# A change to a kernel

A Trainium2 kernel in Tile for eight cores. Each change is traced through the code before it is run; then its result is given, and at the end why.

## The reference

~~~python
import numpy as np
import jax
import jax.numpy as jnp
def _softmax(x, axis=-1):
    return jax.nn.softmax(x, axis=axis)
def _gelu(x):
    return jax.nn.gelu(x, approximate=True)
def _silu(x):
    return jax.nn.silu(x)
def _sigmoid(x):
    return jax.nn.sigmoid(x)
def _layernorm(x, axis=-1, eps=1e-05):
    m = jnp.mean(x, axis=axis, keepdims=True)
    v = jnp.var(x, axis=axis, keepdims=True)
    return (x - m) / jnp.sqrt(v + eps)
def _scatter_add(tgt, idx, src, axis=0):
    return tgt.at[idx].add(src)
def _segment_sum(src, seg, n):
    return jax.ops.segment_sum(src, seg, n)
kernel_name = 'mk_adj_preln_d1_adj_r2_4c57ce'
def setup_float32(seed: int=0):
    np.random.seed(seed)
    _w = jnp.asarray
    def _rec_inputs():
        import jax
        import jax.numpy as jnp
        _gk = jax.random.key(0)
        x = -0.0005207 + 1.001 * jax.random.normal(jax.random.fold_in(_gk, 1), (4096, 128), jnp.float32)
        _a = jax.random.bernoulli(jax.random.fold_in(_gk, 2), 0.00390625, (4096, 4096))
        _a = jnp.logical_or(_a, jnp.eye(4096, dtype=bool))
        _af = _a.astype(jnp.float32)
        _af = _af * jax.random.uniform(jax.random.fold_in(_gk, 3), (4096, 4096), jnp.float32, 0.05, 1)
        adj = _af
        return (x, adj)
    x, adj = _rec_inputs()
    def _L0_gnn_setup():
        import jax, jax.numpy as jnp
        import numpy as np
        N = 4096
        D = 128
        L = 3
        def _cxin_conv(x, a, eps, W, b):
            ax = a @ x
            h = ax + (1.0 + eps[0]) * ax
            for i in range(L):
                h = jax.nn.relu(h @ W[i].T + b[i])
            return h
        key = jax.random.key(0)
        ks = jax.random.split(key, 8)
        s = 1.0 / np.sqrt(D)
        return {'x1': jax.random.normal(ks[0], (N, D), jnp.float32), 'x2': jax.random.normal(ks[1], (N, D), jnp.float32), 'G1': jax.random.uniform(ks[2], (N, N), jnp.float32), 'G2': jax.random.uniform(ks[3], (N, N), jnp.float32), 'eps1': jnp.zeros((1,), jnp.float32), 'eps2': jnp.zeros((1,), jnp.float32), 'W1': jax.random.normal(ks[4], (L, D, D), jnp.float32) * s, 'b1': jnp.zeros((L, D), jnp.float32), 'W2': jax.random.normal(ks[5], (L, D, D), jnp.float32) * s, 'b2': jnp.zeros((L, D), jnp.float32), 'Wm': jax.random.normal(ks[6], (D, 2 * D), jnp.float32) * (1.0 / np.sqrt(2 * D)), 'bm': jnp.zeros((D,), jnp.float32)}
    _L0_gnn_all = _L0_gnn_setup()
    _L0_gnn_in = {k: v for k, v in _L0_gnn_all.items() if k in ('x2', 'eps1', 'eps2', 'W1', 'b1', 'W2', 'b2', 'Wm', 'bm')}
    del _L0_gnn_all
    return {'x': x, 'adj': adj, 'L0_gnn_x2': _L0_gnn_in['x2'], 'L0_gnn_eps1': _L0_gnn_in['eps1'], 'L0_gnn_eps2': _L0_gnn_in['eps2'], 'L0_gnn_W1': _L0_gnn_in['W1'], 'L0_gnn_b1': _L0_gnn_in['b1'], 'L0_gnn_W2': _L0_gnn_in['W2'], 'L0_gnn_b2': _L0_gnn_in['b2'], 'L0_gnn_Wm': _L0_gnn_in['Wm'], 'L0_gnn_bm': _L0_gnn_in['bm']}
def reference_float32(x, adj, L0_gnn_x2, L0_gnn_eps1, L0_gnn_eps2, L0_gnn_W1, L0_gnn_b1, L0_gnn_W2, L0_gnn_b2, L0_gnn_Wm, L0_gnn_bm):
    import jax
    import jax.numpy as jnp
    def _L0_gnn_ref(x1, x2, G1, G2, eps1, eps2, W1, b1, W2, b2, Wm, bm):
        import jax, jax.numpy as jnp
        import numpy as np
        N = 4096
        D = 128
        L = 3
        def _cxin_conv(x, a, eps, W, b):
            ax = a @ x
            h = ax + (1.0 + eps[0]) * ax
            for i in range(L):
                h = jax.nn.relu(h @ W[i].T + b[i])
            return h
        out1 = _cxin_conv(x1, G1, eps1, W1, b1)
        out2 = _cxin_conv(x2, G2, eps2, W2, b2)
        merged = jnp.concatenate((out1, out2), axis=1)
        return merged @ Wm.T + bm
    h = jnp.maximum(_layernorm(x, axis=-1), 0.0)
    x = x + _L0_gnn_ref(h, L0_gnn_x2, adj, adj, L0_gnn_eps1, L0_gnn_eps2, L0_gnn_W1, L0_gnn_b1, L0_gnn_W2, L0_gnn_b2, L0_gnn_Wm, L0_gnn_bm)
    return x
_drawn_inputs = setup_float32
def setup_float32(seed=0):
    import zlib
    import numpy as np
    out = dict(_drawn_inputs(seed))
    spreads = {'L0_gnn_b1': (0.0, 0.301), 'L0_gnn_b2': (0.0, 0.302), 'L0_gnn_bm': (0.0, 0.1)}
    factors = {}
    for name, (base, spread) in spreads.items():
        noise = np.random.default_rng([zlib.crc32(name.encode()), seed]).standard_normal(out[name].shape)
        drawn = base * np.exp(spread * noise) if base else spread * noise
        out[name] = jnp.asarray(drawn.astype(out[name].dtype))
    for name, factor in factors.items():
        out[name] = (out[name] * factor).astype(out[name].dtype)
    return out
def setup_inputs():
    return {k: jnp.asarray(v).astype(jnp.bfloat16) for k, v in setup_float32(0).items()}
def reference(**inputs):
    out = reference_float32(**{k: v.astype(jnp.float32) for k, v in inputs.items()})
    return jax.tree.map(lambda v: v.astype(jnp.bfloat16), out)
~~~

## The kernel

This version passes the check below.

~~~python
from concourse import mybir
import concourse.bass as bass
from concourse.kernels.custom_comms.operand import get_peer_info
from concourse.libnrt import PhysicalAddress, logical_to_physical_core_id
from concourse.masks import make_identity
BF16 = mybir.dt.bfloat16
F32 = mybir.dt.float32
ACTF = mybir.ActivationFunctionType
ALU = mybir.AluOpType
N, D, P = 4096, 128, 128
R = N // 8
IT = R // 32
NCH = 4
CJ = N // NCH
QJ = CJ // 4
ROWS = CJ // P
NB = ROWS // 2
H = R // 2
def core_at(arm, logical):
    return PhysicalAddress.from_phys(logical_to_physical_core_id(logical, arm.node_id_4), node_id=arm.node_id_4)
def input_shard_spec():
    ax = ("core_a", "core_b", "hbm")
    return {"adj": (ax, None)}
def kernel(tc, ins, outs):
    nc = tc.nc
    x, adj, x2 = ins["x"], ins["adj"], ins["L0_gnn_x2"]
    W = [ins["L0_gnn_W1"], ins["L0_gnn_W2"]]
    Bv = [ins["L0_gnn_b1"], ins["L0_gnn_b2"]]
    EPS = [ins["L0_gnn_eps1"], ins["L0_gnn_eps2"]]
    Wm, bm = ins["L0_gnn_Wm"], ins["L0_gnn_bm"]
    out = outs[0]
    pid = nc.sync.partition_id()
    import contextlib
    with contextlib.ExitStack() as st:
        pool = st.enter_context(tc.sbuf_pool(name="sbuf", bufs=1))
        psacc = st.enter_context(tc.psum_pool(name="psacc", bufs=1))
        psw = st.enter_context(tc.psum_pool(name="psw", bufs=4))
        every = pool.tile([P, 8, 4 * D], BF16, name="every")
        ident = pool.tile([P, P], BF16, name="ident")
        make_identity(nc, ident[:])
        adj_sb, x_sb, x2_sb = [], [], []
        for k in range(NCH):
            at = pool.tile([P, IT, QJ], BF16, name=f"adj{k}")
            xt = pool.tile([P, ROWS, D], BF16, name=f"x{k}")
            x2t = pool.tile([P, ROWS, D], BF16, name=f"x2{k}")
            nc.sync.dma_start(out=xt[:], in_=x[k * CJ:(k + 1) * CJ, :].rearrange("(p s) f -> p s f", p=P))
            nc.sync.dma_start(out=x2t[:], in_=x2[k * CJ:(k + 1) * CJ, :].rearrange("(p s) f -> p s f", p=P))
            for a in range(4):
                c0 = k * CJ + a * QJ
                nc.sync.dma_start(out=at[32 * a:32 * a + 32, :, :],
                                  in_=adj[:, c0:c0 + QJ].rearrange("(t r) j -> r t j", r=32))
            adj_sb.append(at); x_sb.append(xt); x2_sb.append(x2t)
        w_sb = pool.tile([P, 8, D], BF16, name="w_sb")
        for b in range(2):
            nc.gpsimd.dma_start(out=w_sb[:, 3 * b:3 * b + 3, :], in_=W[b][:, :, :].rearrange("l o d -> o l d"))
        nc.gpsimd.dma_start(out=w_sb[:, 6:8, :], in_=Wm[:, :].rearrange("o (t d) -> o t d", t=2))
        bcol = pool.tile([P, 2, 3], BF16, name="bcol")
        with nc.allow_non_contiguous_dma(reason="small bias columns"):
            for b in range(2):
                nc.gpsimd.dma_start(out=bcol[:, b, :], in_=Bv[b][:, :].rearrange("l d -> d l"))
        bf = pool.tile([P, 2, 3], F32, name="bf")
        nc.gpsimd.tensor_copy(bf[:], bcol[:])
        epsb = pool.tile([P, 2], BF16, name="epsb")
        for b in range(2):
            nc.gpsimd.dma_start(out=epsb[:, b:b + 1], in_=EPS[b][:].unsqueeze(0).to_broadcast([P, 1]))
        sc = pool.tile([P, 2], F32, name="sc")
        nc.gpsimd.tensor_scalar(sc[:], epsb[:], 2.0, None, op0=ALU.add)
        bmb = pool.tile([P, D], BF16, name="bmb")
        nc.gpsimd.dma_start(out=bmb[:], in_=bm[:].unsqueeze(0).to_broadcast([P, D]))
        xr = pool.tile([P, 4, D], BF16, name="xr")
        nc.sync.dma_start(out=xr[:].rearrange("p (h q) f -> p h (q f)", h=2), in_=x[bass.ds(pid * R, R), :].rearrange("(h p q) f -> p h (q f)", h=2, q=2))
        res = pool.tile([P, 4, D], F32, name="res")
        nc.gpsimd.tensor_tensor(out=res[:], in0=xr[:], in1=bmb[:].unsqueeze(1).to_broadcast([P, 4, D]), op=ALU.add)
        wT = pool.tile([P, 8, D], BF16, name="wT")
        for m in range(8):
            pt = psw.tile([P, D], BF16, name="pt", tag="w")
            nc.tensor.transpose(pt[:], w_sb[:, m, :], ident[:])
            nc.scalar.copy(out=wT[:, m, :], in_=pt[:])
        acc = [[psacc.tile([P, H], F32, name=f"acc{b}{h}") for h in range(2)] for b in range(2)]
        nc.gpsimd.memset(every[:], 0.0)
        epst = pool.tile([P, 1], F32, name="epst")
        nc.gpsimd.memset(epst[:], 1e-5)
        for k in range(NCH):
            aT = pool.tile([P, NB, R, 2], BF16, name=f"aT{k}")
            a32 = adj_sb[k][:].bitcast(F32)
            o32 = aT[:].rearrange("p b n t -> p (b n t)").bitcast(F32).rearrange("p (b n) -> p b n", b=NB)
            for b in range(NB):
                src = a32.rearrange("p t (c b) -> p t c b", b=NB)[:, :, :, b]
                nc.vector.transpose(o32[:, b, :].rearrange("p (t r) -> p t r", t=IT), src)
            stt = pool.tile([P, ROWS // 2, 6], F32, name=f"st{k}")
            for s in range(ROWS // 2):
                nc.vector.bn_stats(out=stt[:, s, :], in_=x_sb[k][:, 2 * s:2 * s + 2, :].rearrange("p s f -> p f s"))
            v = stt[:].rearrange("p s (t c) -> p (s t) c", t=2)
            rstd = pool.tile([P, ROWS], F32, name=f"rstd{k}")
            nc.scalar.activation(rstd[:], v[:, :, 2], ACTF.Sqrt, bias=epst[:], scale=1.0 / D)
            nc.vector.reciprocal(rstd[:], rstd[:])
            nb = pool.tile([P, ROWS], F32, name=f"nb{k}")
            nc.vector.scalar_tensor_tensor(out=nb[:], in0=v[:, :, 1], scalar=-1.0, in1=rstd[:], op0=ALU.mult, op1=ALU.mult)
            h = pool.tile([P, ROWS, D], BF16, name=f"h{k}")
            for s in range(ROWS):
                nc.scalar.activation(h[:, s, :], x_sb[k][:, s, :], ACTF.Relu, bias=nb[:, s:s + 1], scale=rstd[:, s:s + 1])
            for br, src in ((1, x2_sb[k]), (0, h)):
                for s in range(ROWS):
                    for hf in range(2):
                        nc.tensor.matmul(acc[br][hf][:], src[:, s, :],
                                         aT[:, s // 2, hf * H:(hf + 1) * H, s % 2],
                                         start=(k == 0 and s == 0), stop=(k == NCH - 1 and s == ROWS - 1))
        mine = pool.tile([P, 4, D], BF16, name="mine")
        for hf in range(2):
            cur = []
            for br in range(2):
                t = pool.tile([P, H], BF16, name=f"ax{br}{hf}")
                if br == 0:
                    nc.scalar.activation(t[:], acc[br][hf][:], ACTF.Copy, scale=sc[:, br:br + 1])
                else:
                    nc.vector.tensor_scalar(t[:], acc[br][hf][:], sc[:, br:br + 1], None, op0=ALU.mult)
                cur.append(t)
            for l in range(3):
                nxt = []
                for br in range(2):
                    pm = psw.tile([P, H], F32, name="pm", tag="w")
                    nc.tensor.matmul(pm[:], wT[:, 3 * br + l, :], cur[br][:], start=True, stop=True)
                    t = pool.tile([P, H], BF16, name=f"h{br}{hf}{l}")
                    if br == 0:
                        nc.scalar.activation(t[:], pm[:], ACTF.Relu, bias=bf[:, br, l:l + 1])
                    else:
                        nc.vector.tensor_scalar(t[:], pm[:], bf[:, br, l:l + 1], 0.0, op0=ALU.add, op1=ALU.max)
                    nxt.append(t)
                cur = nxt
            for q in range(2):
                po = psw.tile([P, D], F32, name="po", tag="w")
                for br in range(2):
                    nc.tensor.matmul(po[:], cur[br][:].rearrange("f (p q) -> f p q", q=2)[:, :, q], wT[:, 6 + br, :], start=(br == 0), stop=(br == 1))
                nc.vector.tensor_tensor(out=mine[:, 2 * hf + q, :], in0=po[:], in1=res[:, 2 * hf + q, :], op=ALU.add)
        for t in range(2):
            pass
        nc.sync.dma_start(out=out[0:R, :].rearrange("(h p q) f -> p h q f", h=2, q=2), in_=mine[:].rearrange("p (h q) f -> p h q f", h=2))
        with tc.collective(replica_groups=[list(range(8))], shared_outs=[every[:]], sems=1) as cc:
            (recv,) = cc.sems
            for arm in tc.SwitchCoreId([mybir.EngineType.Pool]):
                rank = arm.logical % 8
                root = arm.logical - rank
                peers = [core_at(arm, root + r) for r in range(8)]
                if rank:
                    to = get_peer_info(arm.pa, peers[0])
                    cc.remote_dma(every[:, rank, :], mine[:].rearrange("p t f -> p (t f)"), remote_sem=recv,
                                  pid=to.peer_pid, routing_id=to.peer_routing_id, dma_engine_mask=to.peer_dma_mask)
                else:
                    cc.wait_entry_barrier(synchronizes=[every[:]])
                    inc = sum(get_peer_info(peers[r], peers[0]).peer_dma_mask.bit_count() for r in range(1, 8))
                    cc.wait_inc(recv, inc, acquire=[every[:]])
        nc.sync.dma_start(out=out[R:, :].rearrange("(c h p q) f -> p (c h) (q f)", c=7, h=2, q=2),
                          in_=every[:, 1:, :].rearrange("p c (h z) -> p (c h) z", h=2))
~~~

## The check

Each version is built for the chip and then run in the instruction-level simulator with its race detector on. The run must end, and the outputs must be finite and agree with the reference within bounds. A version can fail by a data race, a semaphore race, a deadlock, NaN or inf, wrong values, a read of memory that it has not written, or a refusal by the build. The simulator fills memory that was never written with NaN and refuses most reads of bytes that still belong to an earlier tile. Tile gives a tile its slot at its first write; tiles of one tag take their slots in the order in which the code first writes them, while other ready work may be reordered; a deadlock over slots is found when the kernel is built.

## Change 1, to the kernel above

~~~diff
--- before.py
+++ after.py
@@ -1,3 +1,4 @@
+import contextlib
 from concourse import mybir
 import concourse.bass as bass
 from concourse.kernels.custom_comms.operand import get_peer_info
@@ -7,20 +8,22 @@
 F32 = mybir.dt.float32
 ACTF = mybir.ActivationFunctionType
 ALU = mybir.AluOpType
+ENG = mybir.EngineType
 N, D, P = 4096, 128, 128
 R = N // 8
-IT = R // 32
 NCH = 4
 CJ = N // NCH
 QJ = CJ // 4
-ROWS = CJ // P
-NB = ROWS // 2
-H = R // 2
+S = CJ // P
+NB = S // 2
+PIECES = [(0, 256), (256, 128), (384, 128)]
+PARTS = [(0, 384), (384, 128)]
+WARM = 4
+def input_shard_spec():
+    return {"adj": (("core_a", "core_b", "hbm"), None)}
 def core_at(arm, logical):
-    return PhysicalAddress.from_phys(logical_to_physical_core_id(logical, arm.node_id_4), node_id=arm.node_id_4)
-def input_shard_spec():
-    ax = ("core_a", "core_b", "hbm")
-    return {"adj": (ax, None)}
+    return PhysicalAddress.from_phys(
+        logical_to_physical_core_id(logical, arm.node_id_4), node_id=arm.node_id_4)
 def kernel(tc, ins, outs):
     nc = tc.nc
     x, adj, x2 = ins["x"], ins["adj"], ins["L0_gnn_x2"]
@@ -29,125 +32,240 @@
     EPS = [ins["L0_gnn_eps1"], ins["L0_gnn_eps2"]]
     Wm, bm = ins["L0_gnn_Wm"], ins["L0_gnn_bm"]
     out = outs[0]
-    pid = nc.sync.partition_id()
-    import contextlib
     with contextlib.ExitStack() as st:
         pool = st.enter_context(tc.sbuf_pool(name="sbuf", bufs=1))
         psacc = st.enter_context(tc.psum_pool(name="psacc", bufs=1))
         psw = st.enter_context(tc.psum_pool(name="psw", bufs=4))
-        every = pool.tile([P, 8, 4 * D], BF16, name="every")
+        every = pool.tile([P, 8, 4, D], BF16, name="every")
+        mine = pool.tile([P, 4, D], BF16, name="mine")
+        zero = pool.tile([P, 512], BF16, name="zero")
         ident = pool.tile([P, P], BF16, name="ident")
+        epst = pool.tile([P, 1], F32, name="epst")
+        nc.gpsimd.memset(epst[:], 1e-5)
+        nc.gpsimd.memset(zero[:], 0.0)
         make_identity(nc, ident[:])
-        adj_sb, x_sb, x2_sb = [], [], []
-        for k in range(NCH):
-            at = pool.tile([P, IT, QJ], BF16, name=f"adj{k}")
-            xt = pool.tile([P, ROWS, D], BF16, name=f"x{k}")
-            x2t = pool.tile([P, ROWS, D], BF16, name=f"x2{k}")
-            nc.sync.dma_start(out=xt[:], in_=x[k * CJ:(k + 1) * CJ, :].rearrange("(p s) f -> p s f", p=P))
-            nc.sync.dma_start(out=x2t[:], in_=x2[k * CJ:(k + 1) * CJ, :].rearrange("(p s) f -> p s f", p=P))
+        nc.gpsimd.memset(every[:], 0.0)
+        coll = st.enter_context(tc.collective(
+            replica_groups=[list(range(8))], shared_outs=[every[:]], sems=len(PARTS)))
+        xt = [pool.tile([P, S, D], BF16, name=f"x{k}") for k in range(NCH)]
+        x2t = [pool.tile([P, S, D], BF16, name=f"xx{k}") for k in range(NCH)]
+        ht = [pool.tile([P, S, D], BF16, name=f"h{k}") for k in range(NCH)]
+        at = [[pool.tile([P, n // 32, QJ], BF16, name=f"adj{k}_{i}") for i, (_, n) in enumerate(PIECES)]
+              for k in range(NCH)]
+        aT = [[pool.tile([P, NB, n, 2], BF16, name=f"aT{k}_{i}") for i, (_, n) in enumerate(PIECES)]
+              for k in range(NCH)]
+        w_sb = pool.tile([P, 8, D], BF16, name="w_sb")
+        wT = pool.tile([P, 8, D], BF16, name="wT")
+        bcol = pool.tile([P, 2, 3], BF16, name="bcol")
+        bf = pool.tile([P, 2, 3], F32, name="bf")
+        epsb = pool.tile([P, 2], BF16, name="epsb")
+        sc = pool.tile([P, 2], F32, name="sc")
+        bmb = pool.tile([P, D], BF16, name="bmb")
+        xr = pool.tile([P, 4, D], BF16, name="xr")
+        res = pool.tile([P, 4, D], F32, name="res")
+        scr = pool.tile([P, 1], F32, name="scr")
+        acc = [[psacc.tile([P, n], F32, name=f"acc{b}{i}") for i, (_, n) in enumerate(PARTS)] for b in range(2)]
+        def load_x(dst, src, k):
+            nc.sync.dma_start(out=dst[k][:], in_=src[k * CJ:(k + 1) * CJ, :].rearrange("(p s) f -> p s f", p=P))
+        def load_adj(k, i):
+            r0, n = PIECES[i]
             for a in range(4):
                 c0 = k * CJ + a * QJ
-                nc.sync.dma_start(out=at[32 * a:32 * a + 32, :, :],
-                                  in_=adj[:, c0:c0 + QJ].rearrange("(t r) j -> r t j", r=32))
-            adj_sb.append(at); x_sb.append(xt); x2_sb.append(x2t)
-        w_sb = pool.tile([P, 8, D], BF16, name="w_sb")
-        for b in range(2):
-            nc.gpsimd.dma_start(out=w_sb[:, 3 * b:3 * b + 3, :], in_=W[b][:, :, :].rearrange("l o d -> o l d"))
-        nc.gpsimd.dma_start(out=w_sb[:, 6:8, :], in_=Wm[:, :].rearrange("o (t d) -> o t d", t=2))
-        bcol = pool.tile([P, 2, 3], BF16, name="bcol")
+                nc.sync.dma_start(out=at[k][i][32 * a:32 * a + 32, :, :],
+                                  in_=adj[r0:r0 + n, c0:c0 + QJ].rearrange("(t r) j -> r t j", r=32))
+        def load_small():
+            for b in range(2):
+                nc.sync.dma_start(out=w_sb[:, 3 * b:3 * b + 3, :], in_=W[b][:, :, :].rearrange("l o d -> o l d"))
+            nc.sync.dma_start(out=w_sb[:, 6:8, :], in_=Wm[:, :].rearrange("o (t d) -> o t d", t=2))
+            pid = nc.sync.partition_id()
+            for r0, n in PARTS:
+                q = n // P
+                nc.sync.dma_start(out=xr[:, r0 // P:r0 // P + q, :],
+                                  in_=x[bass.ds(pid * R + r0, n), :].rearrange("(p q) f -> p q f", q=q))
         with nc.allow_non_contiguous_dma(reason="small bias columns"):
             for b in range(2):
                 nc.gpsimd.dma_start(out=bcol[:, b, :], in_=Bv[b][:, :].rearrange("l d -> d l"))
-        bf = pool.tile([P, 2, 3], F32, name="bf")
-        nc.gpsimd.tensor_copy(bf[:], bcol[:])
-        epsb = pool.tile([P, 2], BF16, name="epsb")
         for b in range(2):
             nc.gpsimd.dma_start(out=epsb[:, b:b + 1], in_=EPS[b][:].unsqueeze(0).to_broadcast([P, 1]))
-        sc = pool.tile([P, 2], F32, name="sc")
+        nc.gpsimd.dma_start(out=bmb[:], in_=bm[:].unsqueeze(0).to_broadcast([P, D]))
+        nc.gpsimd.tensor_copy(bf[:], bcol[:])
         nc.gpsimd.tensor_scalar(sc[:], epsb[:], 2.0, None, op0=ALU.add)
-        bmb = pool.tile([P, D], BF16, name="bmb")
-        nc.gpsimd.dma_start(out=bmb[:], in_=bm[:].unsqueeze(0).to_broadcast([P, D]))
-        xr = pool.tile([P, 4, D], BF16, name="xr")
-        nc.sync.dma_start(out=xr[:].rearrange("p (h q) f -> p h (q f)", h=2), in_=x[bass.ds(pid * R, R), :].rearrange("(h p q) f -> p h (q f)", h=2, q=2))
-        res = pool.tile([P, 4, D], F32, name="res")
-        nc.gpsimd.tensor_tensor(out=res[:], in0=xr[:], in1=bmb[:].unsqueeze(1).to_broadcast([P, 4, D]), op=ALU.add)
-        wT = pool.tile([P, 8, D], BF16, name="wT")
-        for m in range(8):
-            pt = psw.tile([P, D], BF16, name="pt", tag="w")
-            nc.tensor.transpose(pt[:], w_sb[:, m, :], ident[:])
-            nc.scalar.copy(out=wT[:, m, :], in_=pt[:])
-        acc = [[psacc.tile([P, H], F32, name=f"acc{b}{h}") for h in range(2)] for b in range(2)]
-        nc.gpsimd.memset(every[:], 0.0)
-        epst = pool.tile([P, 1], F32, name="epst")
-        nc.gpsimd.memset(epst[:], 1e-5)
-        for k in range(NCH):
-            aT = pool.tile([P, NB, R, 2], BF16, name=f"aT{k}")
-            a32 = adj_sb[k][:].bitcast(F32)
-            o32 = aT[:].rearrange("p b n t -> p (b n t)").bitcast(F32).rearrange("p (b n) -> p b n", b=NB)
+        def transposes(k, i):
+            r0, n = PIECES[i]
+            a32 = at[k][i][:].bitcast(F32).rearrange("p t (c b) -> p t c b", b=NB)
+            o32 = aT[k][i][:].rearrange("p b n t -> p (b n t)").bitcast(F32).rearrange("p (b t r) -> p b t r", b=NB, r=32)
             for b in range(NB):
-                src = a32.rearrange("p t (c b) -> p t c b", b=NB)[:, :, :, b]
-                nc.vector.transpose(o32[:, b, :].rearrange("p (t r) -> p t r", t=IT), src)
-            stt = pool.tile([P, ROWS // 2, 6], F32, name=f"st{k}")
-            for s in range(ROWS // 2):
-                nc.vector.bn_stats(out=stt[:, s, :], in_=x_sb[k][:, 2 * s:2 * s + 2, :].rearrange("p s f -> p f s"))
-            v = stt[:].rearrange("p s (t c) -> p (s t) c", t=2)
-            rstd = pool.tile([P, ROWS], F32, name=f"rstd{k}")
-            nc.scalar.activation(rstd[:], v[:, :, 2], ACTF.Sqrt, bias=epst[:], scale=1.0 / D)
-            nc.vector.reciprocal(rstd[:], rstd[:])
-            nb = pool.tile([P, ROWS], F32, name=f"nb{k}")
-            nc.vector.scalar_tensor_tensor(out=nb[:], in0=v[:, :, 1], scalar=-1.0, in1=rstd[:], op0=ALU.mult, op1=ALU.mult)
-            h = pool.tile([P, ROWS, D], BF16, name=f"h{k}")
-            for s in range(ROWS):
-                nc.scalar.activation(h[:, s, :], x_sb[k][:, s, :], ACTF.Relu, bias=nb[:, s:s + 1], scale=rstd[:, s:s + 1])
-            for br, src in ((1, x2_sb[k]), (0, h)):
-                for s in range(ROWS):
-                    for hf in range(2):
-                        nc.tensor.matmul(acc[br][hf][:], src[:, s, :],
-                                         aT[:, s // 2, hf * H:(hf + 1) * H, s % 2],
-                                         start=(k == 0 and s == 0), stop=(k == NCH - 1 and s == ROWS - 1))
-        mine = pool.tile([P, 4, D], BF16, name="mine")
-        for hf in range(2):
-            cur = []
-            for br in range(2):
-                t = pool.tile([P, H], BF16, name=f"ax{br}{hf}")
-                if br == 0:
-                    nc.scalar.activation(t[:], acc[br][hf][:], ACTF.Copy, scale=sc[:, br:br + 1])
-                else:
-                    nc.vector.tensor_scalar(t[:], acc[br][hf][:], sc[:, br:br + 1], None, op0=ALU.mult)
-                cur.append(t)
-            for l in range(3):
-                nxt = []
+                nc.vector.transpose(o32[:, b], a32[:, :, :, b])
+        rstd = [pool.tile([P, S], F32, name=f"rstd{k}") for k in range(NCH)]
+        nb = [pool.tile([P, S], F32, name=f"nb{k}") for k in range(NCH)]
+        stt = [pool.tile([P, S // 2, 6], F32, name=f"st{k}") for k in range(NCH)]
+        def ln_stats(k):
+            for s in range(S // 2):
+                nc.vector.bn_stats(out=stt[k][:, s, :], in_=xt[k][:, 2 * s:2 * s + 2, :].rearrange("p s f -> p f s"))
+            v = stt[k][:].rearrange("p s (t c) -> p (s t) c", t=2)
+            nc.scalar.activation(rstd[k][:], v[:, :, 2], ACTF.Sqrt, bias=epst[:], scale=1.0 / D)
+        def ln_finish(k):
+            v = stt[k][:].rearrange("p s (t c) -> p (s t) c", t=2)
+            nc.vector.reciprocal(rstd[k][:], rstd[k][:])
+            nc.vector.scalar_tensor_tensor(out=nb[k][:], in0=v[:, :, 1], scalar=-1.0, in1=rstd[k][:], op0=ALU.mult, op1=ALU.mult)
+            for s in range(S):
+                nc.scalar.activation(ht[k][:, s, :], xt[k][:, s, :], ACTF.Relu, bias=nb[k][:, s:s + 1], scale=rstd[k][:, s:s + 1])
+        def gemm(k, i, br, last=False):
+            r0, n = PIECES[i]
+            part = 0 if r0 < PARTS[0][1] else 1
+            o = r0 - PARTS[part][0]
+            src = (ht if br == 0 else x2t)[k]
+            for s in range(S):
+                nc.tensor.matmul(acc[br][part][:, o:o + n], src[:, s, :], aT[k][i][:, s // 2, :, s % 2],
+                                 start=False, stop=(k == NCH - 1 and s == S - 1),
+                                 skip_group_check=True)
+        def w_transposes():
+            for m in range(8):
+                pt = psw.tile([P, D], BF16, name="pt", tag="w")
+                nc.tensor.transpose(pt[:], w_sb[:, m, :], ident[:])
+                nc.scalar.copy(out=wT[:, m, :], in_=pt[:])
+            nc.gpsimd.tensor_tensor(out=res[:], in0=xr[:], in1=bmb[:].unsqueeze(1).to_broadcast([P, 4, D]), op=ALU.add)
+        def mlp_steps(part):
+            r0, n = PARTS[part]
+            q = n // P
+            cur = [None, None]
+            def evac():
                 for br in range(2):
-                    pm = psw.tile([P, H], F32, name="pm", tag="w")
+                    t = pool.tile([P, n], BF16, name=f"ax{br}{part}")
+                    if br == 0:
+                        nc.scalar.activation(t[:], acc[br][part][:], ACTF.Copy, scale=sc[:, br:br + 1])
+                    else:
+                        nc.vector.tensor_scalar(t[:], acc[br][part][:], sc[:, br:br + 1], None, op0=ALU.mult)
+                    cur[br] = t
+            def layer(l):
+                for br in range(2):
+                    pm = psw.tile([P, n], F32, name="pm", tag="w")
                     nc.tensor.matmul(pm[:], wT[:, 3 * br + l, :], cur[br][:], start=True, stop=True)
-                    t = pool.tile([P, H], BF16, name=f"h{br}{hf}{l}")
+                    t = pool.tile([P, n], BF16, name=f"h{br}{part}{l}")
                     if br == 0:
                         nc.scalar.activation(t[:], pm[:], ACTF.Relu, bias=bf[:, br, l:l + 1])
                     else:
                         nc.vector.tensor_scalar(t[:], pm[:], bf[:, br, l:l + 1], 0.0, op0=ALU.add, op1=ALU.max)
-                    nxt.append(t)
-                cur = nxt
-            for q in range(2):
-                po = psw.tile([P, D], F32, name="po", tag="w")
-                for br in range(2):
-                    nc.tensor.matmul(po[:], cur[br][:].rearrange("f (p q) -> f p q", q=2)[:, :, q], wT[:, 6 + br, :], start=(br == 0), stop=(br == 1))
-                nc.vector.tensor_tensor(out=mine[:, 2 * hf + q, :], in0=po[:], in1=res[:, 2 * hf + q, :], op=ALU.add)
-        for t in range(2):
-            pass
-        nc.sync.dma_start(out=out[0:R, :].rearrange("(h p q) f -> p h q f", h=2, q=2), in_=mine[:].rearrange("p (h q) f -> p h q f", h=2))
-        with tc.collective(replica_groups=[list(range(8))], shared_outs=[every[:]], sems=1) as cc:
-            (recv,) = cc.sems
-            for arm in tc.SwitchCoreId([mybir.EngineType.Pool]):
+                    cur[br] = t
+            def merge():
+                po = psw.tile([P, q, D], F32, name="po", tag="w")
+                for j in range(q):
+                    for br in range(2):
+                        nc.tensor.matmul(po[:, j, :], cur[br][:].rearrange("f (p q) -> f p q", q=q)[:, :, j],
+                                         wT[:, 6 + br, :], start=(br == 0), stop=(br == 1))
+                nc.vector.tensor_tensor(out=mine[:, r0 // P:r0 // P + q, :], in0=po[:],
+                                        in1=res[:, r0 // P:r0 // P + q, :], op=ALU.add)
+            return [evac] + [lambda l=l: layer(l) for l in range(3)] + [merge]
+        def gather(part):
+            r0, n = PARTS[part]
+            q0, q = r0 // P, n // P
+            recv = coll.sems[part]
+            for arm in tc.SwitchCoreId([ENG.Pool]):
                 rank = arm.logical % 8
                 root = arm.logical - rank
                 peers = [core_at(arm, root + r) for r in range(8)]
                 if rank:
                     to = get_peer_info(arm.pa, peers[0])
-                    cc.remote_dma(every[:, rank, :], mine[:].rearrange("p t f -> p (t f)"), remote_sem=recv,
-                                  pid=to.peer_pid, routing_id=to.peer_routing_id, dma_engine_mask=to.peer_dma_mask)
+                    coll.remote_dma(every[:, rank, q0:q0 + q, :], mine[:, q0:q0 + q, :], remote_sem=recv,
+                                    pid=to.peer_pid, routing_id=to.peer_routing_id, dma_engine_mask=to.peer_dma_mask)
                 else:
-                    cc.wait_entry_barrier(synchronizes=[every[:]])
+                    coll.wait_entry_barrier(synchronizes=[every[:]])
                     inc = sum(get_peer_info(peers[r], peers[0]).peer_dma_mask.bit_count() for r in range(1, 8))
-                    cc.wait_inc(recv, inc, acquire=[every[:]])
-        nc.sync.dma_start(out=out[R:, :].rearrange("(c h p q) f -> p (c h) (q f)", c=7, h=2, q=2),
-                          in_=every[:, 1:, :].rearrange("p c (h z) -> p (c h) z", h=2))
+                    coll.wait_inc(recv, inc, acquire=[every[:, 1:, q0:q0 + q, :]])
+        def store(part):
+            r0, n = PARTS[part]
+            q0, q = r0 // P, n // P
+            o = out[:, :].rearrange("(c r) f -> c r f", c=8)[:, r0:r0 + n, :].rearrange("c (p q) f -> p c (q f)", q=q)
+            nc.sync.dma_start(out=o[:, 1:, :], in_=every[:, 1:, q0:q0 + q, :].rearrange("p c q f -> p c (q f)"))
+        def store_own(part):
+            r0, n = PARTS[part]
+            q0, q = r0 // P, n // P
+            nc.sync.dma_start(out=out[r0:r0 + n, :].rearrange("(p q) f -> p (q f)", q=q),
+                              in_=mine[:, q0:q0 + q, :].rearrange("p q f -> p (q f)"))
+        with tc.manual_schedule(engines={ENG.PE, ENG.Activation, ENG.DVE, ENG.SP}):
+            load_x(xt, x, 0)
+            load_x(x2t, x2, 0)
+            load_adj(0, 0)
+            load_x(xt, x, 1)
+            load_adj(0, 1)
+            load_adj(0, 2)
+            load_x(x2t, x2, 1)
+            load_adj(1, 0)
+            load_x(xt, x, 2)
+            load_adj(1, 1)
+            load_adj(1, 2)
+            load_x(x2t, x2, 2)
+            load_adj(2, 0)
+            load_x(xt, x, 3)
+            load_adj(2, 1)
+            load_adj(2, 2)
+            load_x(x2t, x2, 3)
+            load_small()
+            load_adj(3, 0)
+            load_adj(3, 1)
+            load_adj(3, 2)
+            nc.scalar.activation(scr[:], epst[:], ACTF.Sqrt)
+            for _ in range(WARM):
+                for i, (_, n) in enumerate(PARTS):
+                    for b in range(2):
+                        nc.tensor.matmul(acc[b][i][:], zero[:, 0:P], zero[:, 0:n], start=True, stop=False,
+                                         skip_group_check=True)
+            ln_stats(0)
+            transposes(0, 0)
+            ln_finish(0)
+            gemm(0, 0, 1)
+            gemm(0, 0, 0)
+            ln_stats(1)
+            transposes(0, 1)
+            transposes(0, 2)
+            ln_finish(1)
+            for br in (1, 0):
+                gemm(0, 1, br)
+                gemm(0, 2, br)
+            transposes(1, 0)
+            ln_stats(2)
+            gemm(1, 0, 1)
+            gemm(1, 0, 0)
+            transposes(1, 1)
+            transposes(1, 2)
+            ln_finish(2)
+            for br in (1, 0):
+                gemm(1, 1, br)
+                gemm(1, 2, br)
+            transposes(2, 0)
+            ln_stats(3)
+            gemm(2, 0, 1)
+            gemm(2, 0, 0)
+            transposes(2, 1)
+            transposes(2, 2)
+            ln_finish(3)
+            for br in (1, 0):
+                gemm(2, 1, br)
+                gemm(2, 2, br)
+            w_transposes()
+            transposes(3, 0)
+            gemm(3, 0, 1)
+            gemm(3, 0, 0)
+            transposes(3, 1)
+            gemm(3, 1, 1)
+            gemm(3, 1, 0)
+            m0, m1 = mlp_steps(0), mlp_steps(1)
+            m0[0]()
+            transposes(3, 2)
+            gemm(3, 2, 1)
+            gemm(3, 2, 0)
+            m0[1]()
+            m1[0]()
+            m0[2]()
+            m1[1]()
+            m0[3]()
+            m1[2]()
+            m0[4]()
+            m1[3]()
+            m1[4]()
+            store_own(0)
+            store_own(1)
+        gather(0)
+        gather(1)
+        store(0)
+        store(1)
~~~

### Trace

1. Hunks in order.
 - Header: `PIECES` (256, 128, 128 rows), `PARTS` (384, 128), `WARM = 4`; `S` = 8 replaces `ROWS`.
 - Tiles: `every` becomes [P, 8, 4, D]; `zero` and `scr` are new; `at`/`aT` split per piece; `acc[b][i]` is [P, 384] or [P, 128]; `every` is memset early and the collective opened early with `sems=2`.
 - Accumulation: zero warm-up matmuls with `start=True`, every `gemm` with `start=False`.
 - Tail: MLP, gather and stores per part; PE, ACT, DVE and SP issue in hand order.

2. PSUM space. Four `acc` tiles take 4 banks (1536 or 512 bytes, each padded to one). Tag "w" has 4 buffers, the largest 384*4 = 1536 bytes, so 4 more. Total 8, exactly the PSUM. SBUF: `at` 32768, `aT` 32768, x/x2/h 24576, `every` 8192, the rest about 15 KiB: near 113 KiB per partition, far from the limit.

3. Do accumulations without `start` begin from something defined? The warm loop runs 4 trips over i and b, writing `acc[b][i][:]` from `zero` with `start=True`. The Trainium skill's PSUM page says such a matmul clears the bits of the bank over the quadrants written, then overwrites and sets bits. M is 128, so all four quadrants; N is 384 or 128, so every column of the tile. After trip 4 each tile holds 0 with bits set. `gemm(0, 0, 1)` with `start=False` adds onto 0. Columns 256:384, first touched by `gemm(0, 1, 1)`, also hold 0 with bits set. No later `start=True` touches those banks. `zero` is written by `nc.gpsimd.memset(zero[:], 0.0)`, which Tile orders before the reads.

4. Are all terms added exactly once? Piece 0 gives part 0, o=0; piece 1 gives part 0, o=256; piece 2 gives part 1, o=0. For k=0..2 the body calls pieces 0, 1, 2 with both branches; k=3 calls `gemm(3, 0, *)`, `gemm(3, 1, *)`, `gemm(3, 2, *)`. That is 4*3*2 calls of 8 matmuls. `m0[0]()` comes after `gemm(3, 1, 0)`, so part 0 is whole when evacuated; `m1[0]()` comes after `gemm(3, 2, 0)`. The stop flag falls on more than one sub-range, with `skip_group_check=True`; per the page it has no hardware effect.

5. Transpose indices. For piece 0, `at` is [128, 8, 256] bf16, 128 floats per t; `(c b)` with b=4 gives c=32. Input partition 32a+r, float 4c+b goes to output partition 32a+c at [b, t, r]. The float holds columns 256a+8c+2b and the next. `xt` partition 32a+c, s=2b+parity is row 256a+8c+s, which matches `aT[k][i][:, s // 2, :, s % 2]`. For n=128, t counts 4: in and out are both [128, 4, 32].

6. Is any tile read before its writer in the hand order? `ln_stats(k)` and `ln_finish(k)` for k=0..3 both precede `gemm(k, 0, 0)`; for k=3 both stand in the k=2 block. `transposes(k, i)` precedes each `gemm(k, i, *)`. `w_transposes()` follows `load_small()` and precedes `m0[1]()`. `epst`, read by the `scr` activation, is memset at the top. In `ln_finish`, `reciprocal` and `scalar_tensor_tensor` are neighbours on VectorE with a read after write; they go through tiles, and Tile generates that semaphore.

7. Can the hand order deadlock? Every dependency points backward in one program order shared by the four listed engines. SP's only compute waits are the two `store_own` at its end. Pool's `res` add waits on `xr` and `bmb`, both loads. Tag "w" allocates 8 `pt`, then `pm` in pairs; each is consumed right after its matmul, so the fifth waits only on an earlier reader. No cycle shows.

8. Merge. `po` is [P, 3, D] float32, 1536 bytes. For j=1 the start clears the bank's bits while j=0 already holds its finished sum. Only bits are cleared, data stays, and column ranges j*128 are disjoint. Column p*3+j goes to partition p, slot j; `xr` reads row `pid*R + 0 + 3p + j` into slot j; `store_own` writes row 3p+j. All three agree. Part 1 has q=1, slot 3, rows 384+p. `lhsT` takes step 3 elements, inside the range the tensor engine page gives for fast weight load.

9. Bank sharing between engines. `m0[0]()` reads `acc[0][0]` on ScalarE and `acc[1][0]` on VectorE while PE then writes `acc[*][1]`: different banks. Within one tile Tile serializes different engines, so no collision remains.

10. Gather. Part 0 sends `mine[:, 0:3, :]` to `every[:, rank, 0:3, :]` with `coll.sems[0]`; part 1 sends slot 3 with `coll.sems[1]`. Shapes match, [128, q, 128]. Can part 1's increments satisfy part 0's wait? No: the semaphores differ, and each wait takes the sum over all 7 senders. Could part 1 landing disturb `store(0)`? The store reads slots 0:3 and the late write goes to slot 3: disjoint bytes.

11. Second `coll.wait_entry_barrier(synchronizes=[every[:]])` on rank 0 within one collective. If the wait consumed its arrivals, the second call would hang. The Trainium skill does not say how that call is built, and its lines are left out. The senders likewise issue two `remote_dma` on one collective with no explicit barrier, so repeated use appears intended. This stays open as a risk, not a finding.

12. Does the early `every` memset race with arrivals? It precedes the collective's opening, with `every` named in `shared_outs`, so readiness follows it. The stores read `every[:, 1:, ...]` after `acquire` of the same slices, and their rows, c=1..7 from r0, do not overlap `store_own`.

13. Operand legality. No GpSimd instruction touches PSUM. The sync loads neither cast nor transpose. `pid` is now taken inside `load_small` on the engine that uses it.

14. Weighing. No fault was followed to a failure. The riskiest new access is accumulation with `start=False` onto the warm-up's banks, closed by the `start=True` zero matmuls over the full tiles. The remaining doubt is the repeated entry barrier, which would appear as a hang. The forecast is a pass.

Verdict before the run: it passes the check (chance of passing: 75 in 100).

### Result

The version passed the check.

## Why change 1 passed

A near version gave wrong values:

~~~text
AssertionError: relative error 2.112117e-01 > 2e-2
assert 0.21121172571299815 < 0.02
~~~

From that version to this one:

~~~diff
--- before.py
+++ after.py
@@ -19,5 +19,5 @@
 PIECES = [(0, 256), (256, 128), (384, 128)]
 PARTS = [(0, 384), (384, 128)]
-WARM = 9
+WARM = 4
 def input_shard_spec():
     return {"adj": (("core_a", "core_b", "hbm"), None)}
@@ -111,5 +111,4 @@
             for s in range(S):
                 nc.scalar.activation(ht[k][:, s, :], xt[k][:, s, :], ACTF.Relu, bias=nb[k][:, s:s + 1], scale=rstd[k][:, s:s + 1])
-        started = set()
         def gemm(k, i, br, last=False):
             r0, n = PIECES[i]
@@ -118,9 +117,7 @@
             src = (ht if br == 0 else x2t)[k]
             for s in range(S):
-                key = (br, part, o)
                 nc.tensor.matmul(acc[br][part][:, o:o + n], src[:, s, :], aT[k][i][:, s // 2, :, s % 2],
-                                 start=key not in started, stop=(k == NCH - 1 and s == S - 1),
+                                 start=False, stop=(k == NCH - 1 and s == S - 1),
                                  skip_group_check=True)
-                started.add(key)
         def w_transposes():
             for m in range(8):
@@ -209,7 +206,9 @@
             load_adj(3, 2)
             nc.scalar.activation(scr[:], epst[:], ACTF.Sqrt)
-            wp = psw.tile([P, 512], F32, name="wp", tag="w")
             for _ in range(WARM):
-                nc.tensor.matmul(wp[:], zero[:, 0:P], zero[:], start=True, stop=True)
+                for i, (_, n) in enumerate(PARTS):
+                    for b in range(2):
+                        nc.tensor.matmul(acc[b][i][:], zero[:, 0:P], zero[:, 0:n], start=True, stop=False,
+                                         skip_group_check=True)
             ln_stats(0)
             transposes(0, 0)
~~~

The riskiest place is the accumulator that two pieces share. `acc[b][0]` is [P, 384] float32, 1536 bytes in one 2 KiB bank. Piece 0 fills columns 0:256 and piece 1 fills columns 256:384. By the Trainium skill's PSUM page, a start matmul clears the written-bits of the whole bank over the quadrants it writes, and leaves the data.

The near version used `start=key not in started` with `key = (br, part, o)`, so `o` = 256 gave a second start in a bank already in use. `gemm(0, 1, br)` runs after `gemm(0, 0, br)` and before `gemm(1, 0, br)`. Its start cleared the bits of columns 0:256. The first matmul of `gemm(1, 0, br)` then overwrote them, dropping all of chunk 0 for 256 of each core's 512 rows. That fits the finite `relative error 2.112117e-01 > 2e-2`.

Here `start=False` in `gemm` leaves starts to the warm-up matmuls. They write zeros over every column of each `acc` tile, before any sum, with bits left set, so all 4 chunks add. In `merge`, each `po` slice is finished before the next start, so the cleared bits cost nothing.

The trace in hindsight. Step 3 decided it: full-width zero matmuls start each bank, and "No later `start=True` touches those banks." Step 8 rightly separates `po`, where a cleared bit meets only finished sums.

One figure is off, without effect: in step 2 the remaining SBUF tiles come to about 18 KiB, not 15, so the total is near 114 KiB, still far from the limit. The rest of the recount agrees: 4 + 4 banks; 4*3*2 = 24 `gemm` calls of 8 matmuls.

Step 11 rested on left-out lines, and its "repeated use appears intended" was a guess; the run ended, which settles the doubt for the simulator. Step 10's disjoint slots hold, and the printed `acquire=[every[:, 1:, q0:q0 + q, :]]` makes each store wait for its own part's count: `wait_inc` itself only declares the count and holds nothing. Chip behaviour is not run.

To carry over. When column pieces of one PSUM bank accumulate in interleaved order, check that no start matmul falls in that bank on the same quadrants once a sum is open; a start clears the bits of the whole bank over the quadrants it writes, not just the columns written.
